# A change to a kernel

A Trainium2 kernel in raw Bass. Each change is traced through the code before it is run; then its result is given, and at the end why.

## The inputs

The reference program's inputs, by name, type and shape:

~~~text
x: float32 [6250, 128]
src: int32 [100000]
dst: int32 [100000]
edge_attr_128: float32 [100000, 128]
edge_type_8: int32 [100000]
L0_gnn_W: float32 [128, 128]
L0_gnn_b: float32 [128]
L0_gnn_We: float32 [128, 128]
L0_gnn_be: float32 [128]
L1_gnn_q_w: float32 [128, 128]
L1_gnn_q_b: float32 [128]
L1_gnn_k_w: float32 [128, 128]
L1_gnn_v_w: float32 [128, 128]
L1_gnn_out_w: float32 [128, 128]
L1_gnn_out_b: float32 [128]
L1_gnn_g1: float32 [128]
L1_gnn_b1: float32 [128]
L1_gnn_lin1_w: float32 [512, 128]
L1_gnn_lin1_b: float32 [512]
L1_gnn_lin2_w: float32 [128, 512]
L1_gnn_lin2_b: float32 [128]
L1_gnn_g2: float32 [128]
L1_gnn_b2: float32 [128]
L2_gnn_W1: float32 [8, 128, 256]
L2_gnn_root1: float32 [128, 256]
L2_gnn_b1: float32 [256]
L2_gnn_W2: float32 [8, 256, 128]
L2_gnn_root2: float32 [256, 128]
L2_gnn_b2: float32 [128]
L3_gnn_Wq: float32 [128, 128]
L3_gnn_bq: float32 [128]
L3_gnn_Wk: float32 [128, 128]
L3_gnn_bk: float32 [128]
L3_gnn_Wv: float32 [128, 128]
L3_gnn_bv: float32 [128]
L3_gnn_Wskip: float32 [128, 128]
L3_gnn_bskip: float32 [128]
L3_gnn_Wgate: float32 [256, 128]
L3_gnn_Wfuse: float32 [128, 128]
~~~

## The kernel

This version passes the check below. Parts that the changes do not touch are left out, as marked.

~~~python
from contextlib import ExitStack
import concourse.bass as bass
from concourse import mybir
P = 128
D = 128
N = 6250
E = 100000
NW = 50
NP = NW * P
REST = N - (N // P) * P
LASTW = N // P
T = 832
TB = 7
TA = TB * P
# ... lines 15 to 17 left out
S = 16
NS = T // S
HID = 256
FF = 512
MOST = (E + (NW - 1) * (P - 1)) // P
# ... lines 23 to 30 left out
class Chain:
    def __init__(self, eng, sem):
        self.eng, self.sem, self.n = eng, sem, 0
    def step(self, ins):
        ins.then_inc(self.sem, 1)
# ... lines 36 to 50 left out
def windows_of(nc, g, engine, first, count=4, at=TA, top=NW - 1):
    _, values = nc.values_load_multi_w_load_instructions(
        g.rows[0:1, bass.ds(first + at, count)], engines=(engine,), min_val=0, max_val=top,
        skip_runtime_bounds_check_because="tile_tables clamps every entry to this range")
    return values
# ... lines 56 to 64 left out
class Stage:
# ... lines 66 to 71 left out
    def sb(self, name, shape, dt=F32):
        return self.ctx.enter_context(self.nc.sbuf_tensor(f"{self.name}_{name}", shape, dt))
    def ps(self, name, shape=(P, 512), dt=F32):
        return self.ctx.enter_context(self.nc.psum_tensor(f"{self.name}_{name}", list(shape), dt))
def survey(nc, g, sem, a):
# ... lines 77 to 79 left out
    with Stage(nc, "sv") as st:
# ... lines 81 to 87 left out
        first = st.sb("first", [P, NW + 1])
# ... lines 89 to 100 left out
        pf, ps = st.ps("pf"), st.ps("ps")
# ... lines 102 to 107 left out
        with nc.Block() as block:
            @block.sync
            def _(sp):
# ... lines 111 to 118 left out
                sp.dma_start(g.x[0:REST, LASTW * D:(LASTW + 1) * D], a["x"][LASTW * P:N, :]).then_inc(x_in, 16)
# ... lines 120 to 127 left out
            def _(pool):
                nc.gpsimd.iota(g.iota_i[:, :], [[1, P]], base=0, channel_multiplier=0).then_inc(made, 1)
                nc.gpsimd.iota(g.tile_i[:, :], [[P, TB]], base=0, channel_multiplier=1).then_inc(made, 1)
# ... lines 131 to 257 left out
def tables(nc, g, sem, a, early, scratch):
# ... lines 259 to 261 left out
    K = NW // 5
# ... lines 263 to 269 left out
    with Stage(nc, "tb") as st:
# ... lines 271 to 280 left out
        ps = st.ps("ps")
# ... lines 282 to 294 left out
        with nc.Block() as block:
            @block.sync
            def _(sp):
# ... lines 298 to 304 left out
                sp.dma_start(g.rows[:, :], g.rows_d).then_inc(out, 16)
# ... lines 306 to 312 left out
                sp.dma_start(view(g.keys_d.tensor, P + T * P, [[P, 1], [1, P]]), pads[:, :]).then_inc(kept, 16)
# ... lines 314 to 337 left out
            def _(act):
# ... lines 339 to 350 left out
                for b in range(B8):
                    bank = pt[b % 2]
                    act.wait_ge(turned, b + 1)
                    if b == TB - 1:
                        nc.scalar.copy(g.late_src[:, :], bank[:, 0:P])
                        nc.scalar.copy(g.late[:, :, :].rearrange("p k e -> p (k e)"), bank[:, P:3 * P]).then_inc(taken, 1)
                    else:
                        bs = slice(min(b, TB - 1) * P, (min(b, TB - 1) + 1) * P)
                        nc.scalar.copy(g.src_i[:, bs], bank[:, 0:P])
                        nc.scalar.copy(g.dloc[:, bs], bank[:, P:2 * P])
# ... lines 361 to 371 left out
            def _(pe):
                for i in range(GR):
                    pe.wait_ge(built, 2 * (i + 1))
                    for k in range(W):
                        mm = nc.tensor.matmul(ps[:, 0:NW], low[:, i % 2, :, k], high[:, i % 2, :, k],
                                              start=(i == 0 and k == 0), stop=(i == GR - 1 and k == W - 1))
                    mm.then_inc(counted, 1)
# ... lines 379 to 388 left out
            def _(dve):
# ... lines 390 to 392 left out
                nc.vector.tensor_copy(lows[:, :, :], g.iota[0:EP, :].unsqueeze(2).broadcast_to([EP, P, W]))
                c.step(nc.vector.tensor_copy(highs[:, :, :], g.iota[0:EP, 0:NW].unsqueeze(2).broadcast_to([EP, NW, W])))
# ... lines 395 to 398 left out
                for i in range(GR):
# ... lines 400 to 409 left out
                    if i == LAY:
# ... lines 411 to 417 left out
                        c.step(nc.vector.scalar_tensor_tensor(ok[:, TB, :], g.iota[:, :], g.off[:, 0:1], ok[:, TB, :],
# ... lines 419 to 447 left out
def make_masks(nc, g, dve, c):
    key, least, edge, edgei, ends, mask = g.key, g.least, g.edge, g.edgei, g.ends, g.mask
    nc.vector.memset(least[:, :], 100.0 * FAR)
    nc.vector.memset(key[T - (TB - 1) * P:, TB - 1, :], -1.0)
# ... lines 452 to 466 left out
def store_masks(g, act):
# ... lines 468 to 471 left out
    for b in range(TB):
        n = min(P, T - b * P)
# ... lines 474 to 476 left out
def sort_edges(nc, g, sem, src, dst, etype, attr):
    LO, HI = P, NW
    S = 4
    with Stage(nc, "so") as st:
# ... lines 481 to 486 left out
        before = st.sb("before", [EP, EP])
        pay_s, idx_s = st.sb("pay_s", [EP, S, 4], I32), st.sb("idx_s", [EP, S], I32)
        frow = st.sb("frow", [EP, S, D])
        ps, pb = st.ps("ps"), st.ps("pb")
        pld, numbered, counted, mm, placed, staged, passed, out = (
# ... lines 492 to 495 left out
        with nc.Block() as block:
# ... lines 497 to 517 left out
            def _(dve):
                with dve.If(dve.value_load(g.unsorted[0:1, 0:1], min_val=0, max_val=E) > 0):
                    c = Chain(dve, placed)
                    nc.vector.memset(ones[:, :], 1.0)
                    c.step(nc.vector.tensor_scalar(before[:, :], g.iota[0:EP, 0:EP], g.tile_f[0:EP, 0:1], None, ALU.is_gt))
# ... lines 523 to 526 left out
                    for turn in range(2):
                        bins = (LO, HI)[turn]
                        if turn:
                            dve.wait_ge(pld, 64)
                        col = pay[:, :, 1]
                        if turn == 0:
# ... lines 533 to 537 left out
                        first = c.n
                        with dve.Fori(0, bins) as b:
                            c.n = first + b
                            c.step(nc.vector.tensor_scalar(mask[:, :], digit[:, :], g.iota[0:EP, bass.ds(b, 1)], None,
                                                           ALU.is_equal, ALU.add, accum_out=count[:, bass.ds(b, 1)]))
                        c.n = first + bins
                        nc.vector.engine_nop().then_inc(counted, 1)
                        dve.wait_ge(mm, turn + 1)
# ... lines 546 to 550 left out
                        first = c.n
                        with dve.Fori(0, bins) as b:
                            c.n = first + 4 * b
                            c.step(nc.vector.tensor_scalar(mask[:, :], digit[:, :], g.iota[0:EP, bass.ds(b, 1)], None,
# ... lines 555 to 559 left out
                        c.n = first + 4 * bins
# ... lines 561 to 566 left out
            def _(pe):
                with pe.If(pe.value_load(g.unsorted[0:1, 0:1], min_val=0, max_val=E) > 0):
                    for turn in range(2):
                        pe.wait_ge(counted, turn + 1)
                        nc.tensor.matmul(ps[0:EP, 0:P], before[:, :], count[:, :], start=True, stop=True)
                        nc.tensor.matmul(pb[0:EP, 0:P], g.ones[0:EP, 0:EP], count[:, :],
                                         start=True, stop=True).then_inc(mm, 1)
            @block.gpsimd
            def _(pool):
                with pool.If(pool.value_load(g.unsorted[0:1, 0:1], min_val=0, max_val=E) > 0):
                    nc.gpsimd.iota(pay[:, :, 3:4], [[1, EC], [0, 1]], base=0, channel_multiplier=EC).then_inc(staged, 1)
                    def stage(i, s):
                        nc.gpsimd.tensor_copy(idx_s[:, s:s + 1], posi[:, bass.ds(i * S + s, 1)]).then_inc(staged, 1)
                    for turn in range(2):
                        pool.wait_ge(numbered, turn + 1)
                        with pool.Fori(0, EC // S) as i:
# ... lines 583 to 586 left out
                            pool.wait_ge(staged, 2 * turn * EC + 2 * S * (i + 1) + 1)
                            pool.nop(nofuse=True)
                            for s in range(S):
                                pool.indirect_dma_start(g.pass_d[turn],
                                                        bass.IndirectOffsetOnAxis(idx_s[:, s:s + 1], 0),
                                                        pay_s[:, s, :], None).then_inc(sent[turn][s], 16)
                            for s in range(S):
                                pool.wait_ge(sent[turn][s], 16 * (i + 1))
# ... lines 595 to 608 left out
class Nodes:
    EACH = 5
    def __init__(self, nc, g, sem, st, name, weights, biases, transposed, scale, queries):
# ... lines 612 to 623 left out
        self.loads = 3 + sum(b is not None for b in biases)
    def window(self, engine, k):
        return window_of(self.nc, self.g, engine, k)
    def x_of(self, v):
        return self.g.x[:, bass.ds(v * D, D)]
# ... lines 629 to 634 left out
    def load(self, sp):
        for k in range(3):
            sp.dma_start(self.w[:, k * D:(k + 1) * D], self.weights[k]).then_inc(self.ld, 16)
            if self.biases[k] is not None:
                sp.dma_start(self.bias[:, k * D:(k + 1) * D], self.biases[k].partition_broadcast(P)).then_inc(self.ld, 16)
    def prepare(self, dve):
# ... lines 641 to 643 left out
        for k in range(3):
            if self.biases[k] is None:
# ... lines 646 to 650 left out
    def keep(self, sp, k):
        first = k - self.EACH + 1
        sp.wait_ge(self.joined, k + 1)
        sp.dma_start(self.g.late_d[:, first * 2 * D:(k + 1) * 2 * D],
                     self.pairs[:, k // self.EACH % 2, :, :, :].rearrange("p w k f -> p (w k f)")).then_inc(self.kept, 16)
    def store(self, sp, k):
        v = self.window(mybir.EngineType.SP, k)
        sp.wait_ge(self.biased, k + 1)
        sp.dma_start(self.g.pair_d[bass.ds(v * P, P), :], self.vk[:, :]).then_inc(self.stored, 16)
# ... lines 660 to 662 left out
    def stats(self, act, k):
        nc = self.nc
        v = self.window(mybir.EngineType.Activation, k)
        act.nop(nofuse=True)
        nc.scalar.activation(self.junk[:, :], self.x_of(v), ACT.Identity,
# ... lines 668 to 672 left out
        nc.scalar.activation(self.junk[:, :], self.x_of(v), ACT.Square, bias=self.less[:, :],
# ... lines 674 to 677 left out
    def scales(self, dve, k):
        nc = self.nc
        dve.wait_ge(self.rooted, k + 1)
        nc.vector.reciprocal(self.rstd[:, :], self.rstd[:, :]).then_inc(self.scaled, 1)
        dve.wait_ge(self.scaled, 2 * k + 1)
        nc.vector.tensor_tensor(self.shift[:, :], self.less[:, :], self.rstd[:, :], ALU.mult).then_inc(self.scaled, 1)
    def join(self, dve, k):
        v = self.window(mybir.EngineType.DVE, k)
        dve.wait_ge(self.normed, k + 1)
        if k >= 2 * self.EACH:
            dve.wait_ge(self.kept, 16 * (k // self.EACH - 1))
        self.nc.vector.tensor_tensor(self.both_of(k), self.x_of(v), self.h_of(k), ALU.add).then_inc(self.joined, 1)
    def norm(self, act, k):
        v = self.window(mybir.EngineType.Activation, k)
        act.wait_ge(self.scaled, 2 * k + 2)
        if k >= 2 * self.EACH:
            act.wait_ge(self.kept, 16 * (k // self.EACH - 1))
        act.nop(nofuse=True)
        self.nc.scalar.activation(self.h_of(k), self.x_of(v), ACT.Relu, bias=self.shift[:, :],
                                  scale=self.rstd[:, :]).then_inc(self.normed, 1)
    def turn(self, pe, k):
        pe.wait_ge(self.normed, k + 1)
        if k >= 1:
            pe.wait_ge(self.moved, k)
        self.nc.tensor.transpose(self.pt[:, 0:D], self.h_of(k), self.g.ident[:, :]).then_inc(self.turned, 1)
    def move(self, act, k):
        act.wait_ge(self.turned, k + 1)
        if k >= 1:
            act.wait_ge(self.projected, k)
        self.nc.scalar.copy(self.ht[:, :], self.pt[:, 0:D]).then_inc(self.moved, 1)
    def project(self, pe, k, first=False):
        pe.wait_ge(self.moved, k + 1)
        if not first:
            pe.wait_ge(self.biased, k)
            pe.wait_ge(self.queried, k)
        self.nc.tensor.matmul(self.po[:, 0:3 * D], self.ht[:, :], self.w[:, :], start=True, stop=True) \
            .then_inc(self.projected, 1)
    def add_bias(self, dve, k, first=False):
        v = self.window(mybir.EngineType.DVE, k)
        dve.wait_ge(self.projected, k + 1)
        self.nc.vector.tensor_tensor(self.query_of(v), self.po[:, 2 * D:3 * D], self.bias[:, 2 * D:],
                                     ALU.add).then_inc(self.queried, 1)
        if not first:
            dve.wait_ge(self.stored, 16 * k)
# ... lines 722 to 756 stand in the diff
                act.wait_ge(nodes.ready, 1)
                for k in range(NW):
# ... lines 759 to 823 stand in the diff
    G = 4
    B = 4
    H = 8
    N1 = T // R
    W0 = 2 * D + RELS
    WARM = 6
    acc, table = g.acc0, g.node_d
    DVE_, ACT_, SP_ = mybir.EngineType.DVE, mybir.EngineType.Activation, mybir.EngineType.SP
    with Stage(nc, "l0e") as st:
        rows = st.sb("rows", [P, R, 2 * D])
        sel = st.sb("sel", [P, 2, G, P])
        narrow = st.sb("narrow", [P, 2, P, G], BF16)
        numbers, dloc16 = st.sb("numbers", [P, P, G], BF16), st.sb("dloc16", [P, T], BF16)
        of_rel = st.sb("of_rel", [P, 2, G, RELS])
        w0, b0 = st.sb("w0", [P, 2, D]), st.sb("b0", [P, 2, D])
        w1, bq = st.sb("w1", [P, 3 * D]), st.sb("bq", [P, D])
        deg, both, part, more, has = (st.sb("deg", [P, 1]), st.sb("both", [P, 2]), st.sb("part", [P, 2]), st.sb("more", [P, 1]),
                                      st.sb("has", [P, 1]))
        ndst, eps = st.sb("ndst", [P, 1]), st.sb("eps", [P, 1])
        zz = st.sb("z", [P, 4, D])
        z, zt, wraw = zz[:, 0:2, :], zz[:, 2:4, :], zz[:, :, :].rearrange("p k f -> p (k f)")
        total, less, var = st.sb("total", [P, 1]), st.sb("less", [P, 1]), st.sb("var", [P, 1])
        rstd, shift = st.sb("rstd", [P, 1]), st.sb("shift", [P, 1])
        junk, hc, ht = st.sb("junk", [P, D]), st.sb("hc", [P, D]), st.sb("ht", [P, D])
        vk, prod = st.sb("vk", [P, 2 * D]), st.sb("prod", [P, D])
        ps = [st.ps(f"ps{b}") for b in range(B)]
        pzt, pz, ph, pv = st.ps("pzt"), st.ps("pz"), st.ps("ph"), st.ps("pv")
        gathered = [sem(f"l0e_g{r}") for r in range(R)]
        loaded = [sem(f"l0e_a{r}") for r in range(R)]
        (chosen, widened, summed, added, ld, dv, turned_w, ready, degreed, degreed_step, rooted0, scaled0, mixed, biased0, turned0, moved0,
         multiplied0, x_done, squared, rooted, scaled, normed, turned, moved, projected, queried, halved, multiplied,
         scored, x_kept, ht_kept, stored) = (
            sem("l0e_" + k) for k in (
                "chosen", "widened", "summed", "added", "ld", "dv", "turnw", "ready", "degreed", "dstep", "root0", "scaled0", "mixed", "biased0",
                "turned0", "moved0", "mult0", "x_done", "squared", "rooted", "scaled", "normed", "turned", "moved",
                "projected", "queried", "vk", "multiplied", "scored", "x_kept", "ht_kept", "stored"))
        def here(k):
            return 0 <= k < NW
        def reach(eng, one, value):
            if value > 0:
                eng.wait_ge(one, value)
        def cols(v, n=D):
            return bass.ds(v * n, n)
        with nc.Block() as block:
            @block.gpsimd
            def _(pool):
                for t in range(T):
                    if t >= R and t % G == 0:
                        pool.wait_ge(summed, t - R + G)
                    pool.indirect_dma_start(rows[:, t % R, 0:D], None, table,
                                            bass.IndirectOffsetOnAxis(g.src_i[:, t:t + 1], 0)).then_inc(gathered[t % R], 16)
            @block.sync
            def _(sp):
# ... lines 877 to 886 left out
                def store(k):
                    if here(k):
                        v = window_of(nc, g, SP_, k)
                        sp.wait_ge(halved, k + 1)
                        sp.dma_start(g.pair_d[bass.ds(v * P, P), :], vk[:, :]).then_inc(stored, 16)
                def steps(features):
                    def rows_of(i):
                        first = windows_of(nc, g, SP_, R * i, R, 0, E - P)
                        for r in range(R):
                            e0 = first[r]
                            reach(sp, summed, R * (i - 1) + r + 1)
                            sp.dma_start(rows[:, r, D:2 * D], features[bass.ds(e0, P), :]).then_inc(loaded[r], 16)
                            if r == 8:
                                keep_turned(i - 6)
                                store(i - 6)
# ... lines 902 to 917 left out
                for i in range(N1, N1 + 4):
                    keep_turned(i - 6)
                    store(i - 6)
# ... lines 921 to 925 left out
            def _(act):
                def widen(n, b):
                    act.wait_ge(chosen, n + 1)
                    reach(act, summed, G * (n - 1))
                    nc.scalar.copy(sel[:, b, :, :], narrow[:, b, :, :].rearrange("p n t -> p t n")).then_inc(widened, 1)
# ... lines 931 to 968 left out
                def move(k):
                    act.wait_ge(turned, k + 1)
                    reach(act, projected, k)
                    reach(act, ht_kept, 16 * k)
                    nc.scalar.copy(ht[:, :], ph[:, 0:D]).then_inc(moved, 1)
                def steps(i, tiles=True, more=True):
# ... lines 975 to 984 left out
                    if here(i - 5):
                        move(i - 5)
# ... lines 987 to 1005 left out
            def _(pe):
                def tile(i, r):
                    if r % G == 0:
                        pe.wait_ge(widened, 4 * i + r // G + 1)
                    reach(pe, added, R * i + r - B + 1)
                    pe.wait_ge(gathered[r], 16 * (i + 1))
                    pe.wait_ge(loaded[r], 16 * (i + 1))
                    nc.tensor.matmul(ps[r % B][:, 0:2 * D], sel[:, r // G % 2, r % G, :], rows[:, r, :], start=True, stop=True)
                    nc.tensor.matmul(ps[r % B][:, 2 * D:W0], sel[:, r // G % 2, r % G, :], of_rel[:, r // G % 2, r % G, :],
                                     start=True, stop=True).then_inc(summed, 1)
# ... lines 1016 to 1026 left out
                def turn(k):
                    pe.wait_ge(normed, k + 1)
                    reach(pe, moved, k)
                    nc.tensor.transpose(ph[:, 0:D], hc[:, :], g.ident[:, :]).then_inc(turned, 1)
                def project(k):
                    pe.wait_ge(moved, k + 1)
                    reach(pe, queried, k)
                    reach(pe, halved, k)
                    nc.tensor.matmul(pv[:, 0:3 * D], ht[:, :], w1[:, :], start=True, stop=True).then_inc(projected, 1)
                def steps(i, tiles=True):
                    for r in range(R):
# ... lines 1038 to 1041 left out
                        if r == 8:
                            if here(i - 4):
                                multiply_sums(i - 4)
                            if here(i - 5):
                                turn(i - 5)
                        if r == 12 and here(i - 5):
                            project(i - 5)
                steps(0)
                pe.wait_ge(ld, 128)
                for k in range(3):
                    mm = nc.tensor.transpose(pv[:, k * D:(k + 1) * D], wraw[:, k * D:(k + 1) * D], g.ident[:, :])
                mm.then_inc(turned_w, 1)
# ... lines 1054 to 1063 left out
            def _(dve):
                c = Chain(dve, dv)
                def add(t, s, w):
                    dve.wait_ge(summed, t + 1)
                    reach(dve, added, t)
                    one = acc[:, bass.ds(w * W0, W0)]
                    nc.vector.tensor_tensor(one, one, ps[s][:, 0:W0], ALU.add).then_inc(added, 1)
                def choose(n, b):
# ... lines 1072 to 1075 left out
                    reach(dve, summed, G * (n - 1))
                    nc.vector.tensor_tensor(
                        of_rel[:, b, :, :], g.rel[:, bass.ds(G * n, G)].unsqueeze(2).broadcast_to([P, G, RELS]),
                        g.iota[:, 0:RELS].unsqueeze(1).broadcast_to([P, G, RELS]), ALU.is_equal).then_inc(chosen, 1)
                held = {}
                def look_ahead(t0):
                    held["ws"] = windows_of(nc, g, DVE_, t0)
# ... lines 1083 to 1113 left out
                def scales(k):
                    dve.wait_ge(rooted, k + 1)
                    nc.vector.reciprocal(rstd[:, :], rstd[:, :]).then_inc(scaled, 1)
                    dve.wait_ge(scaled, 2 * k + 1)
                    nc.vector.tensor_tensor(shift[:, :], less[:, :], rstd[:, :], ALU.mult).then_inc(scaled, 1)
# ... lines 1119 to 1130 left out
                def ranked(i):
                    if i >= 5 and i - 3 < NW:
                        return windows_of(nc, g, DVE_, i - 5, 4, 2 * TA)[0:3]
                    return [window_of(nc, g, DVE_, i - k) if here(i - k) else None for k in (5, 4, 3)]
                def steps(i, tiles=True, more=True):
                    v5, v4, v3 = held["ranks"]
                    for q in range(R // G):
                        if tiles:
                            group(R * i + (q - 1) * G)
                        if tiles and (more or q < 3):
                            choose(4 * i + q + 1, (q + 1) % 2)
                        if tiles:
                            look_ahead(R * i + q * G)
                        if q == 1:
                            held["ranks"] = ranked(i + 1)
                        if q == 0 and here(i - 5):
                            scales(i - 5)
# ... lines 1148 to 1155 left out
                nc.vector.tensor_copy(numbers[:, :, :], g.iota[:, :].unsqueeze(2).broadcast_to([P, P, G]))
                c.step(nc.vector.tensor_copy(dloc16[:, :], g.dloc[:, 0:T]))
# ... lines 1158 to 1182 left out
                group(T - G)
                for i in range(N1, N1 + 3):
                    steps(i, tiles=False)
def after_first(nc, g, sem):
    W0 = 2 * D + RELS
    acc3 = g.acc0[:, :].rearrange("p (w f) -> p w f", f=W0)
    with Stage(nc, "l0b") as st:
        pc = st.ps("pc")
        dv, restored, lined = (sem("l0b_" + k) for k in ("dv", "restored", "lined"))
        with nc.Block() as block:
            @block.tensor
            def _(pe):
                pe.wait_ge(restored, 1)
                nc.tensor.matmul(pc[:, 0:NS], g.ones[0:1, :], g.dloc[0:1, 0:T:S], start=True, stop=True).then_inc(lined, 1)
            @block.vector
            def _(dve):
                c = Chain(dve, dv)
                late = slice((TB - 1) * P, TB * P)
                nc.vector.tensor_copy(g.dloc[:, late], g.late[:, 0, :]).then_inc(restored, 1)
                nc.vector.tensor_reduce(g.deg[:, :], acc3[:, :, 2 * D:], X, ALU.add)
                nc.vector.tensor_copy(g.src_i[:, late], g.late_src[:, :])
                c.step(nc.vector.tensor_copy(g.rel[:, late], g.late[:, 1, :]))
# ... lines 1205 to 1209 left out
class Outputs:
    H = 2
    AW = D + H
    EACH = NW + 2
    FEW = 3
    LOADS = -(-NW // FEW) + 1
    def __init__(self, nc, g, sem, st, a, out, acc):
# ... lines 1217 to 1228 left out
        self.landed = [sem(f"l3o_landed{b}") for b in range(2)]
# ... lines 1230 to 1247 left out
    def wait_landed(self, eng, k):
        j = self.place(k)[0]
        eng.wait_ge(self.landed[j % 2], 16 * (j // 2 + 1 + (j == self.LOADS - 1)))
    def fetch(self, sp, j):
        if j >= 2:
            sp.wait_ge(self.done, self.FEW * (j - 1))
        if j < self.LOADS - 1:
            first, n = j * self.FEW, min(self.FEW, NW - j * self.FEW)
            sp.dma_start(self.pairs[j % 2][:, 0:n, :, :].rearrange("p w k f -> p (w k f)"),
                         self.g.late_d[:, first * 2 * D:(first + n) * 2 * D]).then_inc(self.landed[j % 2], 16)
            return
        for i in range(2):
            at = self.window_rank(sp, i)
            sp.dma_start(self.pairs[j % 2][:, i, :, :].rearrange("p k f -> p (k f)"),
                         self.g.late_d[:, bass.ds(at * 2 * D, 2 * D)]).then_inc(self.landed[j % 2], 16)
# ... lines 1263 to 1267 left out
    def store(self, sp, k):
        if k == 0:
            sp.wait_ge(self.clamped, 1)
        if k < NW:
            v = windows_of(self.nc, self.g, mybir.EngineType.SP, k + P // 2, count=1, at=2 * TA, top=LASTW - 1)[0]
            sp.wait_ge(self.done, k + 1)
            sp.dma_start(self.out[bass.ds(v * P, P), :], self.res[:, k % 2, :]).then_inc(self.sent[k % 2], 16)
            return
        if k == NW:
            for one in self.sent:
                sp.wait_ge(one, 16 * (NW // 2))
        v = LASTW - 1 + k - NW
        rows = min(P, N - v * P)
        sp.wait_ge(self.done, k + 1)
        sp.dma_start(self.out[v * P:v * P + rows, :], self.res[0:rows, k % 2, :]).then_inc(self.sent[k % 2], 16)
# ... lines 1283 to 1285 left out
    def share(self, act, k):
# ... lines 1287 to 1291 left out
        for h in range(self.H):
            at = h * (D // self.H)
            act.nop(nofuse=True)
            ins = nc.scalar.activation(self.z[:, at:at + D // self.H], self.acc[:, self.part(v, at, D // self.H)],
                                       ACT.Copy, scale=self.den[:, h:h + 1])
        ins.then_inc(self.evened, 1)
    def part(self, v, at, n):
        return bass.ds(v * self.AW + at, n) if not isinstance(v, int) else slice(v * self.AW + at, v * self.AW + at + n)
    def move(self, act, k):
        act.wait_ge(self.turned, k + 1)
        if k >= 1:
            act.wait_ge(self.gated, k)
        self.nc.scalar.copy(self.ht[:, :], self.po[:, 0:D]).then_inc(self.moved, 1)
# ... lines 1305 to 1313 left out
    def turn(self, pe, k):
        self.wait_landed(pe, k)
        if k >= 1:
            pe.wait_ge(self.acted, k)
        self.nc.tensor.transpose(self.po[:, 0:D], self.h_of(k), self.g.ident[:, :]).then_inc(self.turned, 1)
# ... lines 1319 to 1362 left out
def attention_edges(nc, g, sem, name, heads, queries, first, acc, aw, outputs=None):
    HD = D // heads
    G = 4
    GS = S // G
    R = 48
    RG = R // G
    V = 4
    own = 2 * heads if first else heads
    late = outputs is not None
# ... lines 1372 to 1374 left out
    with Stage(nc, name) as st:
        o = outputs(st) if late else None
        rows = g.xh[:, 0:R * 2 * D].rearrange("p (r f) -> p r f", f=2 * D)
# ... lines 1378 to 1380 left out
        sel = st.sb("sel", [P, V, G, P])
# ... lines 1382 to 1394 left out
        join = st.sb("join", [P, 2, P])
# ... lines 1396 to 1406 left out
        ps = [st.ps(f"ps{b}") for b in range(NB)]
        pw = [st.ps(f"pw{b}") for b in range(2)]
        px = [pw[b][:, 0:2 * P].rearrange("p (k s h) -> p k s h", k=2, h=HS) for b in range(2)]
        gathered = [sem(f"{name}_g{r}") for r in range(RG)]
# ... lines 1411 to 1421 left out
        with nc.Block() as block:
            @block.gpsimd
            def _(pool):
                for t in range(MOST):
                    n = t // G
                    if t >= R and t % G == 0:
                        pool.wait_ge(weighted, n - RG + 1)
                    pool.indirect_dma_start(rows[:, t % R, :], None, g.pair_d,
                                            bass.IndirectOffsetOnAxis(g.src_i[:, t:t + 1], 0)).then_inc(gathered[n % RG], 16)
# ... lines 1431 to 1459 left out
            def _(pe):
                held = {}
                def look_up(n):
# ... lines 1463 to 1468 left out
                    for i in range(G):
                        mm = nc.tensor.matmul(pq[n % 2][:, i * D:(i + 1) * D], wide[:, n // GS % 2, n % GS * G + i, :],
                                              queries[:, bass.ds(ws[i] * D, D)], start=True, stop=True)
                    mm.then_inc(looked, 1)
# ... lines 1473 to 1490 left out
                def turn_weights(b):
# ... lines 1492 to 1494 left out
                    mm = nc.tensor.transpose(px[b % 2][:, 0, :, :].rearrange("p s h -> p (s h)"), ex[:, :], g.ident[:, :])
                    if first:
                        pe.wait_ge(firsts, b + 1)
                        mm = nc.tensor.transpose(px[b % 2][:, 1, :, :].rearrange("p s h -> p (s h)"), mf[:, :], g.ident[:, :])
                    mm.then_inc(ex_turned, 1)
# ... lines 1500 to 1507 left out
                def sum_up(t):
                    n = t // G
                    if t % G == 0:
                        pe.wait_ge(weighted, n + 1)
                        pe.wait_ge(beside, n + 1)
                        pe.wait_ge(sel_made, n + 1)
                    if t >= TB3 * NB and t % TB3 == 0:
                        pe.wait_ge(added, t - TB3 * (NB - 1))
                    nc.tensor.matmul(slot(t), sel[:, n % V, t % G, :], ve[:, n % V, t % G, :],
                                     start=True, stop=True).then_inc(summed, 1)
# ... lines 1518 to 1569 left out
            def _(act):
# ... lines 1571 to 1595 left out
                def widen_choice(n):
                    act.wait_ge(chosen, n + 1)
                    if n >= V:
                        act.wait_ge(summed, G * (n - V + 1))
                    nc.scalar.copy(sel[:, n % V, :, :], narrow[:, n % 2, :, :].rearrange("p n t -> p t n")).then_inc(sel_made, 1)
                def put_beside(n):
                    b = n // GS
                    act.wait_ge(taken, b + 1)
                    if n >= V:
                        act.wait_ge(summed, G * (n - V + 1))
                    k = n % GS * G
                    if first:
                        ins = nc.scalar.copy(ve[:, n % V, :, D:].rearrange("p i (k h) -> p i k h", k=2),
                                             weights[:, b % 2, :, k:k + G, :].rearrange("p k i h -> p i k h"))
                    else:
                        ins = nc.scalar.copy(ve[:, n % V, :, D:], weights[:, b % 2, 0, k:k + G, 0:heads])
                    ins.then_inc(beside, 1)
# ... lines 1613 to 1646 left out
            def _(dve):
                windows = {}
# ... lines 1649 to 1654 left out
                def choose(n):
                    if n >= 2:
                        dve.wait_ge(sel_made, n - 1)
# ... lines 1658 to 1660 left out
                def product(n):
                    r = n % RG * G
                    dve.wait_ge(gathered[n % RG], 16 * (G * (n // RG) + min(G, MOST - n * G)))
# ... lines 1664 to 1666 left out
                    nc.vector.tensor_tensor(prod[:, n % 2, :, :], pq[n % 2][:, :].rearrange("p (s f) -> p s f", f=D),
                                            rows[:, r:r + G, D:], ALU.mult).then_inc(used, 1)
# ... lines 1669 to 1720 left out
                def take_top(b):
# ... lines 1722 to 1727 left out
                    nc.vector.tensor_tensor(top[:, :], join[:, 0, :], join[:, 1, :], ALU.max).then_inc(topped, 1)
# ... lines 1729 to 1748 left out
                def scale_lead(b):
# ... lines 1750 to 1752 left out
                    if b >= 1:
                        dve.wait_ge(added, S * b)
# ... lines 1755 to 1759 left out
                def weigh(n):
                    k, r = n % GS * G, n % RG * G
                    dve.wait_ge(taken, n // GS + 1)
                    if n >= V:
                        dve.wait_ge(summed, G * (n - V + 1))
# ... lines 1765 to 1768 left out
                def add(t):
                    if t not in windows:
                        ws = windows_of(nc, g, mybir.EngineType.DVE, t)
                        windows.update({t + i: ws[i] for i in range(G)})
                    w = windows.pop(t)
                    dve.wait_ge(summed, min(T, t // TB3 * TB3 + TB3))
                    if t % S == 0:
                        dve.wait_ge(scaled, 2 * (t // S) + 2)
                    if t >= 1:
                        dve.wait_ge(added, t)
                    part = acc[:, bass.ds(w * aw, aw)]
                    nc.vector.tensor_tensor(part, part, slot(t), ALU.add).then_inc(added, 1)
# ... lines 1781 to 1785 left out
                nc.vector.tensor_copy(numbers[:, :, :], g.iota[:, :].unsqueeze(2).broadcast_to([P, P, G])).then_inc(ready, 1)
                nc.vector.tensor_copy(dloc16[:, :], g.dloc[:, 0:T]).then_inc(ready, 1)
# ... lines 1788 to 1885 left out
                if late:
                    dve.wait_ge(added, T)
# ... lines 1888 to 1894 left out
def layer1(nc, g, sem, a, queries, own):
    H = 8
    AW = D + 2 * H
    K = FF // P
    G = 4
    NG = -(-NW // G)
    PARTS = [0, 4, 16, 28, 40, NW]
    CH = 400
    NCH = NP // CH
    RZ = 6
    with Stage(nc, "l1") as st:
        with Stage(nc, "l1acc") as sacc:
# ... lines 1907 to 1911 left out
            with Stage(nc, "l1d") as sd:
# ... lines 1913 to 1948 left out
                with nc.Block() as block:
# ... lines 1950 to 2005 left out
                    def _(pe):
                        pe.wait_ge(ob_in, 32)
                        nc.tensor.transpose(pw[0][:, 0:D], oraw[:, :], g.ident[:, :]).then_inc(wt, 1)
                        def turn(k):
                            lo, hi = of_group(k)
                            pe.wait_ge(summed, k + 1)
                            if k >= 2:
                                pe.wait_ge(moved, k - 1)
                            for j in range(hi - lo):
                                mm = nc.tensor.transpose(pt[k % 2][:, j * D:(j + 1) * D], acc3[:, lo + j, 0:D], g.ident[:, :])
                            mm.then_inc(turned, 1)
# ... lines 2017 to 2029 left out
                        for k in range(K):
                            mm = nc.tensor.transpose(pw[1][:, k * P:(k + 1) * P], w1r[:, k, :], g.ident[:, :])
                        mm.then_inc(wt, 1)
                        for k in range(K):
                            mm = nc.tensor.transpose(pw[2][:, k * P:(k + 1) * P], w2r[:, k * P:(k + 1) * P], g.ident[:, :])
                        mm.then_inc(wt, 1)
# ... lines 2036 to 2043 left out
                        def narrow(i):
                            if i >= 2:
                                pe.wait_ge(added, i - 1)
                            for k in range(K):
                                pe.wait_ge(leaked, i * K + k + 1)
                                mm = nc.tensor.matmul(pf[i % 2][:, 0:CH], w2[:, k, :], ff[:, (i * K + k) % (2 * K), :],
                                                      start=(k == 0), stop=(k == K - 1))
                            mm.then_inc(fused, 1)
# ... lines 2052 to 2060 left out
                    def _(dve):
# ... lines 2062 to 2081 left out
                        def add_own(k):
# ... lines 2083 to 2085 left out
                            nc.vector.tensor_tensor(acc3[:, lo:hi, 0:D], acc3[:, lo:hi, 0:D], v3[:, lo:hi, :],
                                                    ALU.add).then_inc(summed, 1)
# ... lines 2088 to 2092 left out
                        def count(part, k, lo, hi, sem_, need):
                            dve.wait_ge(sem_, need)
                            ins = nc.vector.bn_stats(part[:, k, :], yt[:, lo:min(hi, N)])
                            ins.then_inc(dv, 1)
# ... lines 2097 to 2122 left out
                        def widen_in(i):
                            if i >= 3:
                                dve.wait_ge(added, i - 2)
# ... lines 2126 to 2133 left out
                        def add_in(i):
                            dve.wait_ge(fused, i + 1)
                            dve.wait_ge(x1_ready, i + 1)
                            nc.vector.scalar_tensor_tensor(yt[:, i * CH:(i + 1) * CH], pf[i % 2][:, 0:CH], vec[:, 2:3],
                                                           x1[:, i % 3, :], ALU.add, ALU.add).then_inc(added, 1)
# ... lines 2139 to 2152 left out
def messages(nc, g, sem, spare, w, rest, yt, yc, norm, ps):
    W = 4
    K = -(-NW // W)
# ... lines 2156 to 2167 left out
    with nc.Block() as block:
# ... lines 2169 to 2177 left out
        def _(act):
# ... lines 2179 to 2198 left out
            def move(v):
                act.wait_ge(turned, v + 1)
                if v >= 2:
                    act.wait_ge(mult, 4 * (v - 1))
                nc.scalar.copy(ht[:, v % 2, :], pt[v % 2][:, 0:D]).then_inc(moved, 1)
# ... lines 2204 to 2232 left out
        def _(pe):
            def turn_back(k):
# ... lines 2235 to 2238 left out
                for j in range(hi - lo):
                    mm = nc.tensor.transpose(pz[k % 2][:, j * D:(j + 1) * D], yc[:, k % 2, j * D:(j + 1) * D], g.ident[:, :])
                mm.then_inc(back, 1)
            def turn(v):
                pe.wait_ge(normed, v + 1)
                if v >= 2:
                    pe.wait_ge(moved, v - 1)
                nc.tensor.transpose(pt[v % 2][:, 0:D], g.h[:, v * D:(v + 1) * D], g.ident[:, :]).then_inc(turned, 1)
# ... lines 2247 to 2262 left out
        def _(dve):
# ... lines 2264 to 2278 left out
            def scales(k):
                lo, hi = of_group(k)
                dve.wait_ge(rooted, k + 1)
                c.step(nc.vector.reciprocal(rstd[:, lo:hi], rstd[:, lo:hi]))
                nc.vector.tensor_tensor(shift[:, lo:hi], less[:, lo:hi], rstd[:, lo:hi], ALU.mult).then_inc(scaled, 1)
# ... lines 2284 to 2305 left out
def gather_relations(nc, g, sem, name, table, index, width, acc, a):
    R = 16
    G = 4
    B = 5
    LAG = 3
    K3 = 3 * RELS
    with Stage(nc, name) as st:
        rows = st.sb("rows", [P, R, width])
        sel = st.sb("sel", [P, 2, G, P])
# ... lines 2315 to 2319 left out
        ps = [st.ps(f"ps{b}") for b in range(B)]
# ... lines 2321 to 2329 left out
        gathered = [sem(f"{name}_g{r}") for r in range(R)]
        local_in = [sem(f"{name}_local{b}") for b in range(2)]
        dv, split, selt_made, counted, marked, weighed, coef_made, sel_made, summed, added = (
            sem(f"{name}_{k}") for k in ("dv", "split", "selt", "counted", "marked", "weighed", "coef", "sel", "summed",
# ... lines 2334 to 2338 left out
        with nc.Block() as block:
            @block.gpsimd
            def _(pool):
                for t in range(MOST):
                    if t >= R and t % G == 0:
                        pool.wait_ge(summed, t - R + G)
                    pool.indirect_dma_start(rows[:, t % R, :], None, table,
                                            bass.IndirectOffsetOnAxis(index[:, t:t + 1], 0)).then_inc(gathered[t % R], 16)
            @block.sync
            def _(sp):
                def store(k):
                    v = window_of(nc, g, mybir.EngineType.SP, k)
                    sp.wait_ge(taken, 2 * k + 2)
                    sp.dma_start(g.msg2_d[bass.ds(v * P, P), :], msg[:, k % 2, :]).then_inc(stored[k % 2], 16)
# ... lines 2353 to 2374 left out
            def _(act):
# ... lines 2376 to 2380 left out
                for k in range(NW):
                    v = window_of(nc, g, mybir.EngineType.Activation, k)
                    nc.scalar.copy(xc[:, :], g.h[:, bass.ds(v * D, D)]).then_inc(own_out, 1)
                    act.wait_ge(added, tiles_before(k))
# ... lines 2385 to 2403 left out
            def _(pe):
                def count(s, k0, k1):
# ... lines 2406 to 2408 left out
                    for k in range(k0, k1):
                        if k % G == 0:
                            ws = windows_of(nc, g, mybir.EngineType.PE, s * S + k)
                        mm = nc.tensor.matmul(pn[:, k * K3:(k + 1) * K3], selt[:, s % 2, k, :],
                                              counts[:, bass.ds(ws[k % G] * K3, K3)], start=True, stop=True)
                    if k1 == S:
                        mm.then_inc(counted, 1)
# ... lines 2416 to 2421 left out
                def turn(k):
                    pe.wait_ge(picked, k + 1)
                    pe.wait_ge(own_moved, k + 1)
                    for j in range(2):
                        nc.tensor.matmul(pt[:, j * P:(j + 1) * P], hc[:, j * P:(j + 1) * P], g.ident[:, :],
                                         start=True, stop=False)
                        mm = nc.tensor.matmul(pt[:, j * P:(j + 1) * P], w_own[:, j * P:(j + 1) * P], xt[:, :],
                                              start=False, stop=True)
                    mm.then_inc(turned, 1)
                def multiply_root(k):
                    pe.wait_ge(moved, 2 * k + 2)
                    for j in range(2):
                        mm = nc.tensor.matmul(pr, ht[:, k % 2, j * P:(j + 1) * P], root[:, j, :],
                                              start=(j == 0), stop=(j == 1))
                    mm.then_inc(rooted, 1)
                def multiply(k, b):
                    pe.wait_ge(taken, 2 * k + b)
                    for j in range(2):
                        mm = nc.tensor.matmul(pm[:, :], ht[:, k % 2, j * P:(j + 1) * P],
                                              w[:, j, 4 * b:4 * b + 4, :].rearrange("p r o -> p (r o)"),
                                              start=(j == 0), stop=(j == 1))
                    mm.then_inc(mult, 1)
                pe.wait_ge(split, 1)
                count(0, 0, S)
                for t in range(T):
                    s, k = t // S, t % S
                    if t % G == 0:
                        pe.wait_ge(sel_made, t // G + 1)
                    if t >= B:
                        pe.wait_ge(added, t - B + 1)
                    if t < MOST:
                        pe.wait_ge(gathered[t % R], 16 * (t // R + 1))
                    nc.tensor.matmul(ps[t % B][:, 0:width], sel[:, t // G % 2, t % G, :], rows[:, t % R, :],
                                     start=True, stop=True).then_inc(summed, 1)
# ... lines 2456 to 2476 left out
            def _(dve):
# ... lines 2478 to 2501 left out
                def add(t, w):
                    dve.wait_ge(summed, t + 1)
                    if t >= 1:
                        dve.wait_ge(added, t)
                    part = acc[:, bass.ds(w * width, width)]
                    nc.vector.tensor_tensor(part, part, ps[t % B][:, 0:width], ALU.add).then_inc(added, 1)
# ... lines 2508 to 2527 left out
                for n in range(T // G):
# ... lines 2529 to 2533 left out
                    if n >= 2:
                        dve.wait_ge(summed, (n - 1) * G)
                    if q == 0:
                        dve.wait_ge(coef_made, s + 1)
                    for j in range(G):
                        t = n * G + j
                        ins = nc.vector.tensor_scalar(sel[:, n % 2, j, :], g.iota[:, :], g.dloc[:, t:t + 1],
                                                      g.coef[:, t:t + 1], ALU.is_equal, ALU.mult)
                        if j == G - 1:
                            ins.then_inc(sel_made, 1)
# ... lines 2544 to 2566 left out
def layer3(nc, g, sem, a, out):
    H = 2
# ... lines 2569 to 2581 left out
def gnn_stack(nc, a, out):
    with ExitStack() as ctx:
        sem = Semaphores(nc)
        def sb(name, shape, dt=F32):
            return ctx.enter_context(nc.sbuf_tensor(name, shape, dt))
        g = Held()
        g.iota_i, g.tile_i = sb("iota_i", [P, P], I32), sb("tile_i", [P, TB], I32)
        g.iota, g.tile_f = sb("iota", [P, P]), sb("tile_f", [P, TB])
# ... lines 2590 to 2593 left out
        g.dloc, g.rel, g.coef = sb("dloc", [P, TA]), sb("rel", [P, TA]), sb("coef", [P, TA])
# ... lines 2595 to 2598 left out
        g.rows = sb("rows", [1, 2 * TA + P], I32)
# ... lines 2600 to 2624 left out
        first = middle.enter_context(Stage(nc, "l1t"))
# ... lines 2626 to 2659 left out
~~~

## The check

Each version is built for the chip and then run in the instruction-level simulator with its race detector on. The run must end, and the outputs must be finite and agree with the reference within bounds. A version can fail by a data race, a semaphore race, a deadlock, NaN or inf, wrong values, a read of memory that it has not written, or a refusal by the build. The simulator fills memory that was never written with NaN and refuses most reads of bytes that still belong to an earlier tile.

## Change 1, to the kernel above

~~~diff
--- before.py
+++ after.py
@@ -722,35 +722,41 @@
         self.nc.vector.tensor_tensor(self.vk[:, :], self.po[:, 0:2 * D], self.bias[:, 0:2 * D],
                                      ALU.add).then_inc(self.biased, 1)
 def gather_nodes(nc, g, sem, name, table, index, coef, weights, biases, scale, queries):
-    R = 32
     G = 4
+    R = 48
+    RG = R // G
     B = 6
-    V = 4
+    AHEAD = B - 1
+    N = T // G
+    TURN, PROJECT, BIAS = 6, 7, 8
     with Stage(nc, name) as st:
         rows = st.sb("rows", [P, R, D])
-        sel = st.sb("sel", [P, V, G, P])
+        sel = st.sb("sel", [P, B, G, P])
         ps = [st.ps(f"ps{b}") for b in range(B)]
         nodes = Nodes(nc, g, sem, st, name, weights, biases, False, scale, queries)
-        gathered = [sem(f"{name}_g{r}") for r in range(R // G)]
+        gathered = [sem(f"{name}_g{r}") for r in range(RG)]
         sel_made, summed, added = sem(name + "_sel"), sem(name + "_summed"), sem(name + "_added")
+        def landed(n):
+            return 16 * (G * (n // RG) + min(G, MOST - n * G))
         with nc.Block() as block:
             @block.gpsimd
             def _(pool):
                 for t in range(MOST):
                     n = t // G
                     if t >= R and t % G == 0:
-                        pool.wait_ge(summed, t - R + G)
+                        pool.wait_ge(summed, n - RG + 1)
                     pool.indirect_dma_start(rows[:, t % R, :], None, table, bass.IndirectOffsetOnAxis(index[:, t:t + 1], 0)) \
-                        .then_inc(gathered[n % (R // G)], 16)
+                        .then_inc(gathered[n % RG], 16)
             @block.sync
             def _(sp):
                 nodes.load(sp)
                 for k in range(NW):
                     if k % nodes.EACH == nodes.EACH - 1:
                         nodes.keep(sp, k)
-                    if k >= 1:
-                        nodes.store(sp, k - 1)
-                nodes.store(sp, NW - 1)
+                    if k >= 4:
+                        nodes.store(sp, k - 4)
+                for k in range(NW - 4, NW):
+                    nodes.store(sp, k)
                 nodes.land(sp)
             @block.scalar
             def _(act):
@@ -759,65 +765,71 @@
                     act.wait_ge(added, min(S * (k + 3) + 12, T))
                     nodes.stats(act, k)
                     nodes.norm(act, k)
-                    nodes.move(act, k)
+                    if k >= 2:
+                        nodes.move(act, k - 2)
+                nodes.move(act, NW - 2)
+                nodes.move(act, NW - 1)
             @block.tensor
             def _(pe):
                 pe.wait_ge(nodes.ready, 1)
-                for t in range(T):
-                    n, i, r = t // G, t // S, t % S
-                    if t % G == 0:
-                        pe.wait_ge(sel_made, n + 1)
-                        if t < MOST:
-                            pe.wait_ge(gathered[n % (R // G)], 16 * (G * (n // (R // G)) + min(G, MOST - t)))
-                    if t % 2 == 0 and t >= B:
-                        pe.wait_ge(added, t - B + 2)
-                    nc.tensor.matmul(ps[t % B][:, 0:D], sel[:, n % V, t % G, :], rows[:, t % R, :],
-                                     start=True, stop=True).then_inc(summed, 1)
-                    if i >= 4 and r == 8:
-                        nodes.turn(pe, i - 4)
-                    if i >= 4 and r == 12:
-                        nodes.project(pe, i - 4, first=i == 4)
-                for k in range(NS - 4, NW):
-                    nodes.turn(pe, k)
+                for n in range(N):
+                    i, q = n // (S // G), n % (S // G)
+                    pe.wait_ge(sel_made, n + 1)
+                    if n >= B:
+                        pe.wait_ge(added, G * (n - B + 1))
+                    if n * G < MOST:
+                        pe.wait_ge(gathered[n % RG], landed(n))
+                    for j in range(G):
+                        mm = nc.tensor.matmul(ps[n % B][:, j * D:(j + 1) * D], sel[:, n % B, j, :], rows[:, n % RG * G + j, :],
+                                              start=True, stop=True)
+                    mm.then_inc(summed, 1)
+                    if i >= TURN and q == 0:
+                        nodes.turn(pe, i - TURN)
+                    if i >= PROJECT and q == 2:
+                        nodes.project(pe, i - PROJECT, first=i == PROJECT)
+                for k in range(NS - PROJECT, NW):
+                    if k >= NS - TURN:
+                        nodes.turn(pe, k)
                     nodes.project(pe, k)
             @block.vector
             def _(dve):
                 windows = []
                 def make_sel(n):
-                    if n >= V:
-                        dve.wait_ge(summed, G * (n - V + 1))
-                    for s in range(G):
-                        t = n * G + s
-                        ins = nc.vector.tensor_scalar(sel[:, n % V, s, :], g.iota[:, :], g.dloc[:, t:t + 1],
+                    if n >= B:
+                        dve.wait_ge(summed, n - B + 1)
+                    for j in range(G):
+                        t = n * G + j
+                        ins = nc.vector.tensor_scalar(sel[:, n % B, j, :], g.iota[:, :], g.dloc[:, t:t + 1],
                                                       coef[:, t:t + 1], ALU.is_equal, ALU.mult)
                     ins.then_inc(sel_made, 1)
-                def add(t):
-                    if t % S == 0:
-                        windows[:] = windows_of(nc, g, mybir.EngineType.DVE, t, S)
-                    x = nodes.x_of(windows[t % S])
-                    if t % 2 == 0:
-                        dve.wait_ge(summed, t + 2)
-                    if t >= 1:
-                        dve.wait_ge(added, t)
-                    nc.vector.tensor_tensor(x, x, ps[t % B][:, 0:D], ALU.add).then_inc(added, 1)
+                def add(n):
+                    if n % (S // G) == 0:
+                        windows[:] = windows_of(nc, g, mybir.EngineType.DVE, n * G, S)
+                    dve.wait_ge(summed, n + 1)
+                    for j in range(G):
+                        t = n * G + j
+                        x = nodes.x_of(windows[t % S])
+                        if t >= 1:
+                            dve.wait_ge(added, t)
+                        nc.vector.tensor_tensor(x, x, ps[n % B][:, j * D:(j + 1) * D], ALU.add).then_inc(added, 1)
                 nodes.prepare(dve)
-                make_sel(0)
-                make_sel(1)
-                for n in range(T // G):
+                for n in range(AHEAD):
+                    make_sel(n)
+                for n in range(N):
                     i, q = n // (S // G), n % (S // G)
-                    if n + 2 < T // G:
-                        make_sel(n + 2)
-                    for s in range(G):
-                        add(n * G + s)
+                    if n + AHEAD < N:
+                        make_sel(n + AHEAD)
+                    add(n)
+                    if q == 0 and i >= BIAS:
+                        nodes.add_bias(dve, i - BIAS, first=i == BIAS)
                     if q == 1 and i >= 4:
                         nodes.scales(dve, i - 4)
                     if q == 2 and i >= 4:
                         nodes.join(dve, i - 4)
-                    if q == 3 and i >= 4:
-                        nodes.add_bias(dve, i - 4, first=i == 4)
-                for k in range(NS - 4, NW):
-                    nodes.scales(dve, k)
-                    nodes.join(dve, k)
+                for k in range(NS - BIAS, NW):
+                    if k >= NS - 4:
+                        nodes.scales(dve, k)
+                        nodes.join(dve, k)
                     nodes.add_bias(dve, k)
 def gather_first(nc, g, sem, a, queries, own):
     R = 16
~~~

### Trace

1. Diff, in order.
- Constants: R 32→48, RG=12, AHEAD=5, local N=T//G=208, TURN/PROJECT/BIAS=6/7/8. `rows` becomes 48 slots, `sel` 6 slots, and `gathered` 12 semaphores.
- gpsimd: `summed` is now waited on in groups, and the semaphore index is n%12.
- sync: `store` lags by 4 behind `keep`.
- scalar: `move` lags two windows behind `norm`, with two moves after the loop.
- tensor: four tiles go to one bank `ps[n % 6]`, with one `summed` increment per group. `turn` runs at i-6 and `project` at i-7, with a new tail.
- vector: `make_sel` runs 5 groups ahead, `add` takes a group, `add_bias` runs at i-8, and the tail covers k=44..49.

2. Numbers. NS=832//16=52, NW=50, and MOST=(100000+6223)//128=829. Groups n=0..207 give i=0..51. `rows` grows 8 KiB and `sel` 4 KiB per partition. The rest of the space total is left out. Four outputs of 128 fp32 fill exactly 2 KiB, one bank, and each matmul stays inside it.

3. Are gather slots reused safely? Pool at n=12 waits `summed` ≥ 1, so group 0 has finished reading slots 0..3. At n=100 it waits 89, which covers group 88, the previous owner of that ring place. PE at n=0 waits 16*(0+4)=64, all four DMAs. At n=207 `landed` gives 16*(4*17+min(4,1))=1104: 17 full rounds of 64 plus one DMA of 16. The wait is for the full increment, as the Trainium skill's DMA page requires. Tiles 829..831 read slots 13..15, last filled by tiles 781..783, so those bytes are written. Closed.

4. Can PE overwrite a bank that DVE still reads? At n=6 PE waits `added` ≥ 4*(6-6+1)=4, all four adds of group 0. At n=207 it waits 808, groups through 201, and group 201 owned bank 3 as 207 does. DVE reads bank n%6 after `summed` ≥ n+1, and that increment sits on the group's last matmul. The Trainium skill's TensorE page says matmuls complete in program order, so all four have landed. Each write covers its own columns with start=True and no later accumulation. Closed.

5. Is `sel` safe? `make_sel(6)` waits `summed` ≥ 1, so group 0 is done with slot 0. `make_sel(207)` waits 202, which covers group 201. Closed by `dve.wait_ge(summed, n - B + 1)`.

6. Does the later `turn` lose h? `norm(k+10)` rewrites `h_of(k)`. Act has run `move(k)` before that, since move lags by only two, and `move(k)` waited `turned` ≥ k+1. The read is ordered before the rewrite. `pt` is guarded by `moved` ≥ k and `ht` by `projected` ≥ k. Closed.

7. Does SP cycle with DVE? `add_bias(k)` waits `stored` 16k, and `store(k-1)` comes in SP's trip k+3. A `keep(k+3)` in that trip needs `joined` ≥ k+4. In the main loop `join(k+3)` ran at i=k+7, before `add_bias(k)` at i=k+8. No cycle in the steady state.

8. Does Act's lag cycle with PE in the middle? Take project(10), at i=17, q=2, n=70. It waits `moved` ≥ 11. Act issues `move(10)` in trip k=12, after `norm(12)`, which waits `scaled` ≥ 26. DVE's `scales(12)` runs at i=16, q=1, n=65, needing groups through 65, and PE has summed 71. The wait `biased` ≥ 10 needs `add_bias(9)` at i=17, q=0, n=68, also available. The middle runs because `scales` is four windows ahead of `add_bias` on DVE.

9. Last trips of the main loops. At i=51 DVE does `add_bias(43)`, `scales(47)` and `join(47)`. `scaled` then stands at 96. PE does `turn(45)` and `project(44)`.

10. DVE tail: `for k in range(NS - BIAS, NW)` is k=44..49, with `if k >= NS - 4` true only from k=48. The order is add_bias(44), add_bias(45), add_bias(46), add_bias(47), then scales(48), join(48), add_bias(48), and so on. PE tail: project(45), turn(46), project(46), turn(47), project(47), and so on.

11. k=44: `projected` ≥ 45 comes from `project(44)` at i=51. It passes. k=45: `project(45)` needs `moved` ≥ 46, so `move(45)`, which follows `norm(47)` on Act. `norm(47)` waits `scaled` ≥ 96, present. It passes.

12. k=46: does `add_bias(46)` get its projection? `dve.wait_ge(self.projected, k + 1)` is 47, which needs `project(46)`. That has `pe.wait_ge(self.moved, k + 1)`, also 47, which needs `move(46)`. On Act the only `move(46)` is `nodes.move(act, k - 2)` in trip k=48, after `nodes.norm(act, k)`. `norm(48)` has `act.wait_ge(self.scaled, 2 * k + 2)` = 98.

13. Who raises `scaled` from 96 to 98? Only `scales(48)`, two increments. Its single call is in DVE's tail at k=48, behind `add_bias(46)` on the same in-order stream. The chain closes on itself: DVE add_bias(46) → PE project(46) → Act move(46) → Act norm(48) → DVE scales(48). Could another increment stand in? `scaled` belongs to this Nodes object, and the printed increments are the two in `scales`. `moved` is raised only in `move`, once per window. Nothing bridges the gap.

14. Does data or the schedule alter this? The counts are static Python constants, and every engine reaches the point. The `added` wait of stats(48), min(16*51+12, 832)=828, is satisfied, so Act gets as far as norm(48) and stops there. Every schedule meets this cycle.

15. Weighing: slots, banks and steady-state waits close. The tail cycle is certain, at windows 46 to 48. The SBUF growth cannot be summed and remains only a small alternative. The forecast is a deadlock near the end of the first `gather_nodes` block to run, with DVE waiting for `projected` ≥ 47, PE for `moved` ≥ 47 and Act for `scaled` ≥ 98.

Verdict before the run: it deadlocks (chance of passing: 2 in 100).

### Result

The version deadlocked.

~~~text
DeadlockException: Deadlock detected!
simulate(): machine quiescent with 5 timeline(s) still parked — deadlock:
  Core 0: ACT waits for DVE, DVE waits for PE, PE waits for ACT.
  The program has branches, so an instruction said to be still to come may never run.
  Core 0: ACT is stuck at I-111302 (EventSemaphore, just before kernel.py:696): l2f_scaled (Sem104) is 96 and must be >= 98. DVE I-124156 (Reciprocal, kernel.py:681) would add 1, but comes 7 instructions after I-166089, where DVE is stuck; 3 more instructions would add to it.
  Core 0: DVE is stuck at I-166089 (FusedRegOps, just before kernel.py:718): l2f_projected (Sem108) is 46 and must be >= 47. PE I-113132 (Matmult, kernel.py:713) would add 1, but comes 1 instruction after I-113131, where PE is stuck; 3 more instructions would add to it.
  Core 0: PE is stuck at I-113131 (EventSemaphore, just before kernel.py:713): l2f_moved (Sem107) is 46 and must be >= 47. ACT I-111312 (TensorCopy, kernel.py:707) would add 1, but comes 4 instructions after I-111302, where ACT is stuck; 3 more instructions would add to it.
  Core 0: PL is stuck at I-124227 (EventSemaphore, just after kernel.py:748): barrier_Pool_Activation_PE_DVE_SP_gather (Sem96) is 0 and must be >= 4. SP I-124224 (Drain, just after kernel.py:659) would add 1, but comes 18 instructions after I-109554, where SP is stuck; 11 more instructions would add to it.
  ... the rest is left out
~~~

## Trying a fix

Step 13 names this cycle: `l2f_scaled` 96 of 98 stops ACT at norm(48), `l2f_projected` 46 of 47 stops DVE at add_bias(46), `l2f_moved` 46 of 47 stops PE at project(46). The DVE tail must keep the main loop's four-window lead.

~~~diff
--- before.py
+++ after.py
@@ -828,8 +828,8 @@
                         nodes.join(dve, i - 4)
                 for k in range(NS - BIAS, NW):
-                    if k >= NS - 4:
-                        nodes.scales(dve, k)
-                        nodes.join(dve, k)
                     nodes.add_bias(dve, k)
+                    if k + BIAS - 4 < NW:
+                        nodes.scales(dve, k + BIAS - 4)
+                        nodes.join(dve, k + BIAS - 4)
 def gather_first(nc, g, sem, a, queries, own):
     R = 16
~~~

Now scales(48) and join(48) follow add_bias(44), and those of 49 follow add_bias(45). Thus norm(48) precedes add_bias(46). SP's keep(49), which needs joined 50 and stands before store(45), is also released before add_bias(46) waits for stored 736. Taking both joins before add_bias(44) would instead stall project(45) on biased 45. Counts and space are unchanged; a race hidden by the deadlock remains a small risk. Chance of passing: 91 in 100.

The patched version passed the check.

The run confirms the patched DVE tail in this check; a chip did not run it. It cures the fault: the waits and the change's lags stay, and only the tail's order moves, so nothing is given up. "must keep the main loop's four-window lead" is too strong: by the printed waits, `scales` and `join` of 48 and 49 must precede `add_bias(46)`, and `join(49)` must follow `add_bias(44)`, because `norm(49)` stands behind `move(46)`, which needs `turn(46)`, and that stands behind `project(45)` and its wait for `biased` 45. Both pairs could also stand after `add_bias(45)`, with a shorter lead. The run did not test the hidden `keep(49)` stall alone.

## Why change 1 failed

The deciding rule comes from the code: an in-order stream cannot pass a wait whose only increments depend on that wait. Before the change, `move(k)` followed `norm(k)` directly, and the DVE tail ran `scales`, `join`, `add_bias` for each k. No move depended on a later window's scale. By these static counts a chip would hang too (not run).

The trace in hindsight. The forecast of a deadlock was right, and for the real cause. Steps 12 and 13 decided it, with steps 10 and 11 fixing the tail order and the last window that passes. Step 7 closes SP's order for the steady state; in the tail, `join(49)` behind `add_bias(46)` would have closed a second ring through SP. Step 6 rests partly on the left-out `h_of` and the shape of `pairs` for its reuse after ten windows. The SBUF total left open in step 2 is settled for the patched version, which was built and passed the check.

To carry over. When a software pipeline's stages get different lags, unroll the tail loops of all engines for the last windows and check that each wait's increment is not behind that same wait, through any chain of waits on the other engines.
